# A change to a kernel

A Trainium2 kernel in raw Bass. Each change is traced through the code before it is run; then its result is given, and at the end why.

## The inputs

The reference program's inputs, by name, type and shape:

~~~text
x: float32 [32, 128, 128]
ctx_1024: float32 [32, 128, 128]
mask_BxS2_ff0: float32 [32, 128]
g_xattn: float32 [1]
g_ffn: float32 [1]
L0_xattn_wq: float32 [128, 128]
L0_xattn_bq: float32 [128]
L0_xattn_wk: float32 [128, 128]
L0_xattn_bk: float32 [128]
L0_xattn_wv: float32 [128, 128]
L0_xattn_bv: float32 [128]
L0_xattn_wo: float32 [128, 128]
L0_xattn_bo: float32 [128]
L0_ffn_gate_w: float32 [128, 8]
L0_ffn_w1: float32 [8, 128, 512]
L0_ffn_w3: float32 [8, 128, 512]
L0_ffn_w2: float32 [8, 512, 128]
~~~

## The kernel

This version passes the check below. Parts that the changes do not touch are left out, as marked.

~~~python
from contextlib import ExitStack
import numpy as np
import concourse.bass as bass
from concourse import mybir
P = 128
F32 = mybir.dt.float32
BF16 = mybir.dt.bfloat16
I32 = mybir.dt.int32
U32 = mybir.dt.uint32
ALU = mybir.AluOpType
ACT = mybir.ActivationFunctionType
AX = mybir.AxisListType
# ... lines 13 to 17 left out
def build(nc, x, ctx_in, mask_in, g_xattn, g_ffn, wq, bq, wk, bk, wv, bv, wo, bo, gate_w, w1, w3, w2, out):
    B, S, D = x.shape
    E, _, F = w1.shape
    assert S == P and D == P
    DK = D // H
    T = B * S
    GB = 4
    NG = B // GB
    GT = GB * S
    FC = F // P
    SCALE = float(1.0 / np.sqrt(DK))
# ... lines 29 to 35 left out
    assert WINDOW == QUART and 2 * GLOBAL == QUART and ROWS_K + PARTS <= WIN_AT[1] and ROWS_X <= P
# ... lines 37 to 41 left out
    NT = 2 * T // P + E - 1
    CAP = T + P
    XW = D + 2
    X_IDX, X_GATE = D, D + 1
    XE = D + E + 1
    X_MEAN = XE - 1
# ... lines 48 to 54 stand in the diff
    with ExitStack() as stack:
        def sb(name, shape, dt=F32):
            return stack.enter_context(nc.sbuf_tensor(name, shape, dt))
        def sem(name):
            return stack.enter_context(nc.semaphore(name))
# ... lines 60 to 66 left out
        stats = sb_early("stats", [P, B, 6])
        mv = sb_early("mv", [P, B, 2])
        rstd = sb_early("rstd", [P, B])
        std_x = sb_early("std_x", [P, B])
        shift = sb_early("shift", [P, B])
        cg = sb_early("cg", [P, 2, GB, D])
        xn = sb_early("xn", [P, 2, GB, D])
        xnT = sb_early("xnT", [P, 2, GT])
        ctxT = sb_early("ctxT", [P, 2, GT])
        qkf = sb_early("qkf", [P, 2, 2, GT])
        early.close()
# ... lines 78 to 84 stand in the diff
        tile_e = sb("tile_e", [P, NT], I32)
        stays = sb("stays", [P, NT])
        behind = sb("behind", [P, NT], I32)
        tile_r = sb("tile_r", [P, NT], I32)
        assert E == NG and 2 * PARTS * GT * 2 == (2 * F + FC * D) * 4
        EW = 2 * F + FC * D
        w_sb_all = sb("w_all", [P, E, EW])
        parts = w_sb_all[:].bitcast(BF16).rearrange("p g (n t) -> p g n t", t=GT)
        ident = sb("ident", [P, P])
# ... lines 94 to 102 left out
        iota_t = sb("iota_t", [P, NT])
        ones_s = sb("ones_s", [P, 2 * E])
# ... lines 105 to 110 stand in the diff
        wo_x = sb("wo_x", [P, XE])
        bo_x = sb("bo_x", [P, XE])
        gate_c = sb("gate_c", [P, E + 1])
        minus_mean = sb("minus_mean", [P, P])
        w_by_dim = {n: sb(f"w_by_dim_{n}", [P, D]) for n in ("q", "k")}
# ... lines 116 to 119 left out
        bv_row = sb("bv_row", [P, D])
        oT = sb("oT", [P, 2 * P])
        gates = sb("gates", [P, 2])
        tg = sb("tg", [P, 2])
        mrow = sb("mrow", [B, S])
# ... lines 125 to 130 stand in the diff
        rsplit = sb("rsplit", [P, 2, P // H, H])
        upper = rsplit[:].bitcast(BF16).rearrange("p u a (h w) -> p u a h w", w=2)
# ... lines 133 to 140 left out
        small_loaded = sem("small_loaded")
        WEIGHTS = 4
# ... lines 143 to 148 stand in the diff
        gates_ready = sem("gates_ready")
        xn_written = sem("xn_written")
# ... lines 151 to 186 left out
        def ctx_at(g):
# ... lines 188 to 190 left out
            return pT[:].rearrange("p h s -> p (h s)")[:, (slot - 2) * GT:(slot - 1) * GT]\
                .rearrange("p (b d) -> p b d", d=D)
# ... lines 193 to 207 left out
        def ps_qk(g, u):
            if isinstance(g, int) and g == NG - 1:
                return ps2[:, 0:2]
            return ps2[:, 2:4] if u == 0 else ps1
        def part(g, n):
            return parts[:, g, n:2 * PARTS - n:2 * PARTS - 1 - 2 * n]
        def project_sync(sp):
            x_v = x.rearrange("b s d -> s b d")
            def load_x(i):
                n = B // XCH
# ... lines 218 to 249 left out
        def window_rows(pool):
# ... lines 251 to 275 left out
            pool.affine_select(out=span, in_=span, compare_op=ALU.is_ge, fill=0.0, base=-QUART,
                               pattern=[[0, QUART]], channel_multiplier=1).then_inc(win_ready, 1)
# ... lines 278 to 283 stand in the diff
            for m in (ident, ident_b):
                pool.affine_select(out=m[:], in_=m[:], compare_op=ALU.not_equal, fill=1.0, base=0,
                                   pattern=[[-1, P]], channel_multiplier=1).then_inc(ident_ready, 1)
            window_rows(pool)
            pool.memset(minus_mean[:], -1.0 / D).then_inc(mean_ready, 1)
            pool.memset(gate_c[:, E:E + 1], -1.0 / D).then_inc(mean_ready, 1)
            pool.wait_ge(proj_loaded, 16 * PROJ)
            for n, scale in (("q", SCALE), ("k", 1.0)):
                pool.tensor_scalar(w_by_dim[n][:].rearrange("p (d h) -> p d h", h=H),
                                   w_sb[n][:].rearrange("p (h d) -> p d h", d=DK), scale, 0.0, ALU.mult, ALU.add)\
                    .then_inc(by_dim_ready, 1)
            pool.memset(va[:, :, :, DK:VW], 1.0)
# ... lines 296 to 303 left out
            def last_part(g):
                pool.wait_ge(split1, g * 2 + 2)
                pool.tensor_tensor(part(g, 2), qkf[:, g % 2], part(g, 1), ALU.subtract).then_inc(parts_ready, 1)
            pool.memset(wmask[:], 0.0).then_inc(pool_step, 1)
            pool.memset(tri[:], 1.0).then_inc(pool_step, 1)
# ... lines 309 to 314 stand in the diff
            pool.wait_ge(pool_step, 5)
            pool.memset(to_next[:, E - 1:E], -float((E - 1) * EW))
            pool.memset(to_next[:, 2 * E - 1:2 * E], 0.0)
            pool.memset(starts[:, 2 * E:2 * E + 1], float(E * CAP))
# ... lines 319 to 328 left out
            for t, pattern, base, mult in ((iota_e, [[1, E]], 0, 0), (cap_e, [[CAP, E]], 0, 0),
                                           (iota_t, [[1, NT]], 0, 0), (idx_f, [[0, 2], [S, GB]], 0, 1)):
                pool.iota(t[:], pattern, base=base, channel_multiplier=mult, allow_small_or_imprecise_dtypes=True)
            for g in range(NG - 2):
                if g == 1:
# ... lines 334 to 342 stand in the diff
                .then_inc(proj_loaded, 16)
            def std(i):
                n = B // XCH
                act.wait_ge(var_ready, i + 1)
                nc.scalar.activation(std_x[:, i * n:(i + 1) * n], mv[:, i * n:(i + 1) * n, 1], ACT.Sqrt)\
                    .then_inc(std_ready, 1)
            act.dma_start(wo_x[:, 0:D], wo).then_inc(router_loaded, 16)
            act.dma_start(bo_x[:, 0:D], bo.partition_broadcast(P)).then_inc(router_loaded, 16)
# ... lines 351 to 358 left out
            def copy_turned(g, u):
                act.wait_ge(ctx_turned, g + 1)
                nc.scalar.copy(ctxT[:, u], ps2[:, 1]).then_inc(turned_copied, 1)
                act.wait_ge(xn_turned, g + 1)
                nc.scalar.copy(xnT[:, u], ps2[:, 0]).then_inc(turned_copied, 1)
# ... lines 364 to 369 left out
            def normalise(g, u):
                act.wait_ge(shift_ready, g // 2 + 1)
                if g >= 2:
                    act.wait_ge(xn_turned, g - 1)
                for j in range(GB):
                    b = g * GB + j
                    nc.scalar.activation(xn[:, u, j], xs[:, b], ACT.Identity, bias=shift[:, b:b + 1],
                                         scale=rstd[:, b:b + 1]).then_inc(xn_written, 1)
            normalise(0, 0)
            normalise(1, 1)
# ... lines 380 to 383 left out
            nc.scalar.copy(gate_c[:, 0:E], psy[:, 0:E]).then_inc(router_ready, 1)
            nc.scalar.copy(oT[:], psy[:, P:3 * P]).then_inc(router_ready, 1)
            copy_turned(1, 1)
            normalise(2, 0)
# ... lines 388 to 392 left out
            normalise(3, 1)
# ... lines 394 to 396 left out
            normalise(4, 0)
# ... lines 398 to 400 left out
            for g in range(3, NG - 2):
                copy_turned(g + 1, (g + 1) % 2)
                normalise(g + 2, g % 2)
# ... lines 404 to 406 left out
        def project_vector(dve):
            def statistics(i):
                n = B // XCH
# ... lines 410 to 416 left out
                nc.vector.tensor_scalar(mv[:, i * n:(i + 1) * n, 1], mv[:, i * n:(i + 1) * n, 1], EPS, None,
                                        ALU.add).then_inc(var_ready, 1)
            def invert(i):
                n = B // XCH
# ... lines 421 to 436 left out
            def bias_v(g):
                dve.wait_ge(v_done, g + 1)
                nc.vector.tensor_tensor(
# ... lines 440 to 442 left out
                    ALU.add).then_inc(v_copied, 1)
            def split(g, u):
# ... lines 445 to 454 left out
                nc.vector.tensor_copy(part(g, 1), qkf[:, u]).then_inc(split1, 1)
# ... lines 456 to 475 left out
        def project_tensor(pe):
            def turn(g, u, between=None):
# ... lines 478 to 489 left out
            def project(g, u):
# ... lines 491 to 496 left out
                if not (isinstance(g, int) and g == 0):
# ... lines 498 to 502 left out
            def turn_router():
                pe.wait_ge(router_loaded, 16 * ROUTER)
                pe.wait_ge(mean_ready, 2)
                nc.tensor.matmul(psy[:, 0:E], ident[:], gate_sb[:], start=True, stop=False)
                nc.tensor.matmul(psy[:, 0:E], minus_mean[:], gate_sb[:], start=False, stop=True)
                nc.tensor.transpose(psy[:, P:2 * P], wo_x[:, 0:D], ident[:])
                nc.tensor.transpose(psy[:, 2 * P:3 * P], bo_x[:, 0:D], ident[:]).then_inc(router_turned, 1)
            def project_gates(g, u):
                pe.wait_ge(router_ready, 2)
                if not (isinstance(g, int) and g == 0):
# ... lines 513 to 518 left out
            turn(0, 0, turn_router)
            turn(1, 1)
            pe.wait_ge(proj_loaded, 16 * PROJ)
            pe.wait_ge(by_dim_ready, 2)
            for g in range(NG - 2):
                project(g, g % 2)
                project_gates(g, g % 2)
                turn(g + 2, g % 2)
# ... lines 527 to 531 left out
        squares = sb("squares", [P, D])
# ... lines 533 to 543 left out
        ed = sb("ed", [P, GB])
        ed1 = sb("ed1", [P, GB])
# ... lines 546 to 567 left out
        res_done = sem("res_done")
# ... lines 569 to 572 left out
        xr_ready = sem("xr_ready")
        xr_copied = sem("xr_copied")
        choice_step = sem("choice_step")
# ... lines 576 to 581 stand in the diff
        oh_summed = sem("oh_summed")
        gates_written = sem("gates_written")
        pos_ready = sem("pos_ready")
        rows_ready = sem("rows_ready")
        scattered = [sem(f"scattered{u}") for u in range(2)]
        AHEAD = 3
        UNROLL = 2 * GB
        LOOPS = B // UNROLL - 2
# ... lines 590 to 595 left out
        class At:
            def __init__(self, it, c):
# ... lines 598 to 603 left out
                self.turn = it * (UNROLL // GB // 2) + c // GB // 2
                self.known = isinstance(it, int)
            def plus(self, n):
                return At(self.it, self.c + n)
            def exists(self):
                return not self.known or 0 <= self.b < B
            def is_past(self, n):
                return not self.known or self.b >= n
        def batches(eng, step):
            for c in range(UNROLL):
                step(At(0, c))
            with eng.Fori(1, 1 + LOOPS) as it:
                for c in range(UNROLL):
                    step(At(it, c))
            for c in range(UNROLL):
                step(At(B // UNROLL - 1, c))
        class Group:
            def __init__(self, at, less):
# ... lines 622 to 624 left out
                self.known = at.known
            def exists(self):
                return not self.known or 0 <= self.g < NG
            def is_past(self, n):
                return not self.known or self.g >= n
        def route(at, phase):
            g = Group(at, 1)
            return g if at.j == phase and g.exists() else None
        def stand_alone(eng):
            eng.sem_inc(wait_passed[eng is nc.gpsimd], 1)
        AFTER = At(B // UNROLL - 1, UNROLL)
        LAST = Group(AFTER, 1)
        LATE = 18
        COUNTED = B - 2 * GB
        BEGUN = NG - 2
        PLANNING = tuple(COUNTED + n for n in range(1, 5))
        def begin_sums(sp, groups, n):
            sp.wait_ge(res_done, groups.stop * GB)
# ... lines 643 to 645 left out
        def attend_sync(sp):
            def load_weights(e, n):
# ... lines 648 to 655 left out
                else:
                    to = w_sb_all[:, e, 2 * F:].rearrange("p (c d) -> p c d", d=D)
# ... lines 658 to 680 left out
        def attend_tensor(pe, project_group, project_gates):
# ... lines 682 to 685 left out
            def score_max(at, banks=range(NB)):
                col = at.j * S
                if at.j % 2 == 0 and 0 in banks:
                    pe.wait_ge(qk_loaded[at.u][at.j // 2], at.turn * (16 * LOADS) + 16 * LOADS)
# ... lines 690 to 698 left out
            def turn_max(at):
                pe.wait_ge(npart_ready, at.b + 1)
                if at.is_past(3) and (r := route(at.plus(-3), 2)):
                    pe.wait_ge(rank_taken, r.g + 1)
                if at.known and at.b == COUNTED + 3:
# ... lines 704 to 706 left out
                if at.is_past(4):
                    pe.wait_ge(res_done, at.b - 3)
                elif at.known and at.b == 0:
                    pe.wait_ge(router_ready, 4)
                nc.tensor.transpose(ps_np, rsplit[:, at.c % 2].rearrange("p a h -> p (a h)"), ident[:])\
# ... lines 712 to 738 left out
            def turn_values(at):
                pe.wait_ge(oT_ready, at.b + 1)
                for n in range(2):
                    ins = nc.tensor.transpose(psm[:, n * P:(n + 1) * P], oT[:, n * P:(n + 1) * P], ident[:])
                ins.then_inc(o_turned, 1)
            def turn_attn(at):
                pe.wait_ge(attn_ready, at.b + 1)
                if at.is_past(1):
                    pe.wait_ge(res_done, at.b)
                if at.plus(3).exists():
                    pe.wait_ge(npT_ready, at.b + 4)
                nc.tensor.transpose(ps_aT, attn[:].rearrange("p h d -> p (h d)"), ident[:]).then_inc(attn_turned, 1)
            def project(at, before=None):
                pe.wait_ge(attnT_ready, at.b + 1)
                if before:
                    before()
# ... lines 755 to 767 left out
                pe.wait_ge(oh_summed, groups + 1)
                nc.tensor.matmul(ps_l[:, 0:E], ones_b[:], oh_sum[:], start=True, stop=True).then_inc(counted, 1)
# ... lines 770 to 778 stand in the diff
                    pe.wait_ge(rank_taken, NG - 1)
                    pe.wait_ge(res_done, B)
                    ranks(LAST)
                elif t == 9:
                    pe.wait_ge(rank_taken, NG)
                    count(NG)
            def step(at):
                last, ahead = at.plus(-1), at.plus(AHEAD)
                if at.exists():
                    score(at)
                if at.is_past(1) and last.exists():
                    turn_values(last)
                if ahead.exists():
# ... lines 792 to 797 stand in the diff
                    score_max(ahead, range(2, 3))
                if at.is_past(1) and last.exists():
                    turn_attn(last)
# ... lines 801 to 804 left out
                if at.is_past(1) and last.exists():
                    if (r := route(at, 2)):
                        project(last, lambda: ranks(r))
                    elif at.known and at.b == COUNTED:
                        project(last, lambda: count(EARLY))
                    else:
                        project(last)
# ... lines 812 to 828 left out
            return after, late
        def attend_scalar(act, first_part):
            def copy_max(at):
# ... lines 832 to 834 left out
                nc.scalar.copy(npT[:, at.c % 2], ps_np_upper[0:PARTS * H]).then_inc(npT_ready, 1)
# ... lines 836 to 846 left out
            def copy_values(at):
                act.wait_ge(pv_done, at.b + 1)
                nc.scalar.copy(oT[:], psm[:, 0:2 * P]).then_inc(oT_ready, 1)
            def copy_attn(at):
                act.wait_ge(attn_turned, at.b + 1)
                nc.scalar.copy(attnT[:], ps_aT).then_inc(attnT_ready, 1)
            def norm_rows(r, half):
                act.wait_ge(r_pool, r.g * 3 + 3)
                for j in range(half * (GB // 2), (half + 1) * (GB // 2)):
                    nc.scalar.activation(xr[:, r.u, 0, j, 0:D], xs[:, r.g * GB + j], ACT.Identity,
                                         bias=shift2[:, j:j + 1], scale=rstd2[:, j:j + 1]).then_inc(xr_ready, 1)
            def copy_choice(r):
                act.wait_ge(xr_ready, (r.g + 1) * GB)
                nc.scalar.copy(xr[:, r.u, 1, :, 0:D], xr[:, r.u, 0, :, 0:D]).then_inc(xr_copied, 1)
            def square(at):
                if at.is_past(1):
                    act.wait_ge(squared, at.b)
                act.wait_ge(res_done, at.b + 1)
                nc.scalar.activation(squares[:], xs[:, at.b], ACT.Square, bias=xs_all[:, at.b, X_MEAN:XE],
                                     accum_out=var2[:, at.u, at.j:at.j + 1]).then_inc(squared, 1)
            def odds(r):
                act.wait_ge(gap_ready, r.g + 1)
                nc.scalar.activation(ed[:], ed[:], ACT.Exp).then_inc(odds_ready, 1)
            def step(at):
                last, ahead = at.plus(-1), at.plus(AHEAD)
                if at.is_past(1) and last.exists():
                    copy_values(last)
# ... lines 874 to 876 left out
                if (r := route(at, 3)):
                    odds(r)
# ... lines 879 to 884 stand in the diff
                    norm_rows(r, 0)
                if (r := route(at, 3)):
                    norm_rows(r, 1)
                    copy_choice(r)
                if at.is_past(2):
# ... lines 890 to 908 stand in the diff
            nc.scalar.copy(wo_x[:, D:XE], psy[:, 0:E + 1]).then_inc(router_ready, 1)
            nc.scalar.copy(bo_x[:, D:XE], psy[:, P:P + E + 1]).then_inc(router_ready, 1)
# ... lines 911 to 914 left out
            return after, late
        def attend_vector(dve, bias_v, split, take_gates):
# ... lines 917 to 924 left out
            def residual(at):
# ... lines 926 to 928 left out
                nc.vector.scalar_tensor_tensor(out=xs_all[:, at.b], in0=ps_y, scalar=tg[:, 0:1], in1=xs_all[:, at.b],
                                               op0=ALU.mult, op1=ALU.add).then_inc(res_done, 1)
# ... lines 931 to 942 left out
            def normalise(at):
                dve.wait_ge(o_turned, at.b + 1)
                nc.vector.reciprocal(rden[:], ps_on[:, :, DK]).then_inc(rden_ready, 1)
                dve.wait_ge(rden_ready, at.b + 1)
                nc.vector.tensor_tensor(attn[:], ps_on[:, :, 0:DK], rden[:].unsqueeze(2).to_broadcast([P, H, DK]),
                                        ALU.mult).then_inc(attn_ready, 1)
            gbe = [P, GB, E]
            kgbe = [P, 2, GB, E]
            def choose(r, part):
                before = r.g * (2 * GB + 3)
                if part == 0:
                    nc.vector.tensor_copy(lg[:], xs_all[:, bass.ds(r.g * GB, GB), D:D + E]).then_inc(choice_step, 1)
                    dve.wait_ge(choice_step, before + 1)
# ... lines 956 to 958 left out
                elif part == 1:
                    dve.wait_ge(choice_step, before + GB + 1)
# ... lines 961 to 965 left out
                    nc.vector.tensor_tensor(ed[:], top[:, :, 1], top[:, :, 0], ALU.subtract).then_inc(choice_step, 1)
                else:
                    dve.wait_ge(choice_step, before + 2 * GB + 2)
# ... lines 969 to 971 left out
                    dve.wait_ge(choice_step, before + 2 * GB + 3)
                    nc.vector.tensor_tensor(ohb[:], oh[:, 0], oh[:, 1], ALU.add).then_inc(oh_ready, 1)
            def scale_gap(r):
                dve.wait_ge(r_pool, r.g * 3 + 2)
                nc.vector.tensor_tensor(ed[:], ed[:], rstd2[:], ALU.mult).then_inc(gap_ready, 1)
            def take_ranks(r):
                dve.wait_ge(ranked, r.g + 1)
                nc.vector.tensor_tensor(rank[:], ps_l.rearrange("p (b e) -> p b e", e=E),
                                        cap_e[:].unsqueeze(1).to_broadcast(gbe), ALU.add).then_inc(rank_taken, 1)
                dve.wait_ge(rank_taken, r.g + 1)
            def places(r, part):
                if part == 0:
                    nc.vector.tensor_tensor(tmp[:], oh[:], rank[:].unsqueeze(1).to_broadcast(kgbe), ALU.mult)
                    nc.vector.tensor_reduce(new_oh[:], ohb[:].rearrange("p b e -> p e b"), AX.X, ALU.add)\
                        .then_inc(place_step, 1)
                elif part == 1:
                    dve.wait_ge(place_step, r.g * 4 + 1)
                    nc.vector.tensor_reduce(posf[:], tmp[:], AX.X, ALU.add).then_inc(place_step, 1)
                    nc.vector.tensor_tensor(oh_sum[:], oh_sum[:], new_oh[:], ALU.add).then_inc(oh_summed, 1)
                else:
                    dve.wait_ge(odds_ready, r.g + 1)
                    nc.vector.tensor_scalar(ed1[:], ed[:], 1.0, None, ALU.add).then_inc(place_step, 1)
                    dve.wait_ge(place_step, r.g * 4 + 3)
                    nc.vector.reciprocal(ed1[:], ed1[:]).then_inc(place_step, 1)
            def step(at):
# ... lines 997 to 1010 stand in the diff
                    if part == 2:
                        split_max(ahead if ahead.exists() else None, out)
                        if (r := route(at, 2)):
                            take_ranks(r)
                            scale_gap(r)
                        if at.known and at.b == COUNTED:
                            dve.wait_ge(counted, 1)
                            nc.vector.tensor_copy(cnt[:], ps_l[:, 0:E]).then_inc(count_taken, 1)
                    if chosen:
                        choose(chosen, part)
                    if placed:
                        places(placed, part)
                if at.known and at.b in PLANNING:
                    plan_sure(dve, PLANNING.index(at.b))
            def after(part):
                if part == 0:
                    normalise(AFTER.plus(-1))
                else:
                    residual(AFTER.plus(-1))
            def late(t):
                if 2 <= t <= 4:
                    choose(LAST, t - 2)
                elif t == 6:
# ... lines 1034 to 1040 stand in the diff
            split(NG - 2, 0)
            bias_v(NG - 2)
            take_gates(NG - 2)
# ... lines 1044 to 1054 left out
            return after, late
        def attend_gpsimd(pool, last_part):
            def add_bias(g):
                rows = xs_all[:, bass.ds(g * GB, GB)]
                pool.tensor_tensor(rows, rows, bo_x[:].unsqueeze(1).to_broadcast([P, GB, XE]), ALU.add)\
                    .then_inc(bias_added, 1)
            def copy_v(at):
# ... lines 1062 to 1064 left out
                pool.tensor_copy(vst[:, at.c % 2].rearrange("p i (s w) -> p (i s) w", w=VS)[:, :, 0:VW],
                                 va[:, at.b]).then_inc(vst_ready, 1)
            def route_std(r):
                pool.wait_ge(squared, (r.g + 1) * GB)
                stand_alone(pool)
                pool.tensor_scalar(rstd2[:], var2[:, r.u], 1.0 / D, EPS, ALU.mult, ALU.add).then_inc(r_pool, 1)
                pool.wait_ge(r_pool, r.g * 3 + 1)
                pool.tensor_tensor(rstd2[:], rstd2[:], minus_half[:], ALU.pow).then_inc(r_pool, 1)
# ... lines 1073 to 1075 left out
            def route_tokens(r):
                pool.tensor_copy(xr_u[:, r.u, :, :, X_IDX], idx_f[:]).then_inc(rows_ready, 1)
                pool.wait_ge(rows_ready, r.g * 2 + 1)
                stand_alone(pool)
# ... lines 1080 to 1087 stand in the diff
                    .then_inc(gates_written, 1)
                pool.wait_ge(gates_written, r.g * 2 + 1)
                stand_alone(pool)
                pool.tensor_tensor(xr[:, r.u, 1, :, X_GATE], xr[:, r.u, 0, :, X_GATE], ed[:], ALU.mult)\
                    .then_inc(gates_written, 1)
            def scatter(r, rows):
# ... lines 1094 to 1098 left out
                for n in rows:
                    j, k = n // 2, n % 2
                    pool.indirect_dma_start(
                        out=rows_d, out_offset=bass.IndirectOffsetOnAxis(ap=pos[:, r.u, k, j:j + 1], axis=0),
                        in_=xr[:, r.u, k, j], in_offset=None).then_inc(scattered[r.u], 16)
# ... lines 1104 to 1109 left out
            def step(at):
                sent = Group(at, 2)
                if at.plus(1).exists():
                    copy_v(at.plus(1))
                if at.known and at.b + 1 < NG:
                    add_bias(at.b + 1)
                if (r := route(at, 2)):
                    route_std(r)
                    route_tokens(r)
                if at.known and at.b == 2:
                    padding_rows()
                if sent.exists():
                    if at.j == 0:
                        place_rows(sent)
                    scatter(sent, (range(0, 2), range(2, 5), range(5, 7), range(7, 8))[at.j])
                if at.j == 3 and sent.exists() and (not at.known or sent.g + 2 < NG):
                    pool.wait_ge(scattered[sent.u], sent.half * (2 * GB * 16) + 2 * GB * 16)
# ... lines 1127 to 1133 left out
            pool.tensor_scalar(bo_x[:], bo_x[:], tg[:, 0:1], 0.0, ALU.mult, ALU.add).then_inc(pool_step, 1)
            pool.wait_ge(pool_step, 9)
            add_bias(0)
            def late(t):
                n = t - (LATE - 2 * GB)
                if t < GB:
# ... lines 1140 to 1145 stand in the diff
                place_rows(Group(AFTER, 2))
                scatter(Group(AFTER, 2), range(GB))
                route_std(LAST)
                route_tokens(LAST)
            batches(pool, step)
            return after, late
# ... lines 1152 to 1163 left out
        assert SURE < NT and (NT - SURE) * 2 * E <= GT * H // 4
# ... lines 1165 to 1175 left out
        def tiles_of(dve, rounding):
            plan_then(dve, nc.vector.tensor_scalar(cnt_f[:], cnt[:], float(rounding), None, ALU.add))
# ... lines 1178 to 1180 left out
        def run_ends(dve, n):
            plan_then(dve, nc.vector.tensor_tensor_scan(run_end[:, 0:n], ones_s[:, 0:n], runs[:, 0:n], 0.0,
                                                        ALU.mult, ALU.add))
            plan_then(dve, nc.vector.scalar_tensor_tensor(out=jump[:, 0:n], in0=runs[:, 0:n], scalar=-float(P),
                                                          in1=starts[:, 1:n + 1], op0=ALU.mult, op1=ALU.add))
            plan_then(dve, nc.vector.tensor_tensor(jump[:, 0:n], jump[:, 0:n], starts[:, 0:n], ALU.subtract))
        def place_tiles(dve, lo, hi, n, part):
            shape = [P, hi - lo, n]
            is_past, by = (t[:, 0:(hi - lo) * n].rearrange("p (t n) -> p t n", n=n) for t in (past, past_by))
            if part == 0:
# ... lines 1191 to 1194 left out
            elif part == 1:
                plan_then(dve, nc.vector.tensor_reduce(tile_ef[:, lo:hi], by, AX.X, ALU.add))
# ... lines 1197 to 1200 left out
                plan_then(dve, nc.vector.tensor_scalar(stays[:, at:hi], stays[:, at:hi], -16.0, 16.0,
                                                       ALU.mult, ALU.add))
                plan_then(dve, nc.vector.tensor_copy(behind[:, at:hi], stays[:, at:hi]))
            elif part == 2:
                plan_then(dve, nc.vector.tensor_tensor(by, is_past, jump[:, 0:n].unsqueeze(1).to_broadcast(shape),
                                                       ALU.mult))
            else:
                plan_then(dve, nc.vector.tensor_reduce(tile_f[:, lo:hi], by, AX.X, ALU.add))
                plan_then(dve, nc.vector.scalar_tensor_tensor(out=tile_f[:, lo:hi], in0=iota_t[:, lo:hi],
                                                              scalar=float(P), in1=tile_f[:, lo:hi],
                                                              op0=ALU.mult, op1=ALU.add))
                nc.vector.tensor_copy(tile_r[:, lo:hi], tile_f[:, lo:hi]).then_inc(planned, 1)
                dve.wait_ge(planned, 1 if lo == 0 else 2)
        def plan_sure(dve, part):
            if part == 0:
                dve.wait_ge(count_taken, 1)
                tiles_of(dve, 0)
            elif part == 1:
                plan_then(dve, nc.vector.tensor_copy(runs[:, 0:E], nt_f[:]))
                plan_then(dve, nc.vector.tensor_copy(starts[:, 0:E], cap_e[:]))
                plan_then(dve, nc.vector.scalar_tensor_tensor(out=starts[:, E:2 * E], in0=nt_f[:], scalar=float(P),
                                                              in1=cap_e[:], op0=ALU.mult, op1=ALU.add))
                run_ends(dve, E)
            else:
                dve.wait_ge(scored, (B - GB) * NB)
                for n in range(2 * part - 4, 2 * part - 2):
                    place_tiles(dve, 0, SURE, E, n)
        def plan_rest(dve, part):
            if part == 0:
                dve.wait_ge(counted, 2)
                plan_then(dve, nc.vector.tensor_copy(cnt[:], ps_l[:, 0:E]))
                plan_then(dve, nc.vector.tensor_tensor(end_f[:], cnt[:], cap_e[:], ALU.add))
                nc.vector.tensor_copy(end_i[:], end_f[:]).then_inc(end_ready, 1)
            elif part == 1:
                tiles_of(dve, P - 1)
            elif part == 2:
                plan_then(dve, nc.vector.tensor_tensor(runs[:, E:2 * E], nt_f[:], runs[:, 0:E], ALU.subtract))
                run_ends(dve, 2 * E)
            elif part <= 6:
                place_tiles(dve, SURE, NT, 2 * E, part - 3)
# ... lines 1241 to 1250 left out
        xg_u = xg[:].bitcast(U32)
# ... lines 1252 to 1255 left out
        xg_loaded = [sem(f"xg_loaded{u}") for u in range(RING)]
        xg_turned = sem("xg_turned")
        xgT_ready = sem("xgT_ready")
        gate_done = sem("gate_done")
        up_done = sem("up_done")
        w13_ready = sem("w13_ready")
        silu_done = sem("silu_done")
# ... lines 1263 to 1275 stand in the diff
                for c in range(lo, lo + RING):
                    step(it * RING + c, c % RING, it + c // RING)
            for t in range(lo + turns * RING, hi):
                step(t, t % RING, t // RING)
        def expert(eng, t):
# ... lines 1281 to 1287 stand in the diff
                w_sb_all[:].rearrange("p e f -> p (e f)")[:, bass.ds(expert(dve, t), 2 * F)])\
                .then_inc(w13_ready, 1)
        def experts_sync(sp):
# ... lines 1291 to 1297 stand in the diff
                sp.wait_ge(scattered[u], len(range(u, EARLY, 2)) * (2 * GB * 16))
            for t in range(RING):
                load(t, t, 0)
            begin_sums(sp, range(BEGUN, NG), 1)
            tiles(sp, load, RING, SURE)
            plan_sync(sp)
            tiles(sp, load, SURE, NT)
# ... lines 1305 to 1307 left out
        def copy_out(eng, half):
            rows = out.rearrange("b s d -> (b s) d")
            at = slice(half * (T // 2), (half + 1) * (T // 2))
# ... lines 1311 to 1322 stand in the diff
                for n, (bank, done) in enumerate(((ps_a, gate_done), (ps_b, up_done))):
                    for c in range(FC):
                        ins = nc.tensor.matmul(bank[u % 2][:, c * P:(c + 1) * P], w13[:, u % 2, n, c * P:(c + 1) * P],
                                               xgT[:], start=True, stop=True)
                    ins.then_inc(done, 1)
            def down(t, u, at):
                pe.wait_ge(hid_ready, t + 1)
                pe.wait_ge(yt_ready, t + 1)
                for c in range(FC):
                    ins = nc.tensor.matmul(ps_d, hidT[:, u % 2, c * P:(c + 1) * P],
                                           w_sb_all[:].rearrange("p e f -> p (e f)")[:, bass.ds(at + 2 * F + c * D, D)],
                                           start=(c == 0), stop=(c == FC - 1))
                ins.then_inc(down_done, 1)
            def step(t, u, turn):
# ... lines 1337 to 1358 stand in the diff
            tiles(pe, step, LATE, NT - 1)
            before, own = expert(pe, NT - 2), expert(pe, NT - 1)
# ... lines 1361 to 1393 stand in the diff
            step(NT - 1, (NT - 1) % RING, (NT - 1) // RING)
            scale_out(NT - 1, (NT - 1) % RING, (NT - 1) // RING)
            wait_sent(act)
            copy_out(act, 1)
        def experts_vector(dve, after, late):
            def gated(t, u, turn):
# ... lines 1400 to 1403 left out
            def step(t, u, turn):
                gated(t, u, turn)
                copy_weights(dve, t + 2, u)
            after(0)
            gated(0, 0, 0)
            copy_weights(dve, 2, 0)
            after(1)
            late(0)
            for t in range(1, LATE):
                step(t, t % RING, t // RING)
                late(t)
            tiles(dve, step, LATE, NT - 2)
            for t in range(NT - 2, NT):
# ... lines 1417 to 1435 stand in the diff
            pool.wait_ge(sum_begun[1], 16 * (NG - BEGUN))
            for t in range(LATE):
                send(t, t % RING, t // RING)
                late(t)
            pool.wait_ge(planned, 2)
            tiles(pool, send, LATE, NT)
            wait_sent(pool)
        with nc.Block() as block:
# ... lines 1444 to 1449 left out
            def _(pe):
                last_groups = project_tensor(pe)
                after, late = attend_tensor(pe, *last_groups)
                experts_tensor(pe, after, late)
            @block.scalar
            def _(act):
                last_groups = project_scalar(act)
                after, late = attend_scalar(act, last_groups)
                experts_scalar(act, after, late)
            @block.vector
            def _(dve):
                last_groups = project_vector(dve)
                after, late = attend_vector(dve, *last_groups)
                experts_vector(dve, after, late)
            @block.gpsimd
            def _(pool):
                last_groups = project_gpsimd(pool)
                after, late = attend_gpsimd(pool, last_groups)
                experts_gpsimd(pool, after, late)
# ... lines 1469 to 1471 left out
def kernel(**inputs):
# ... lines 1473 to 1476 left out
    for name in _INS:
        a = np.ascontiguousarray(inputs[name])
# ... lines 1479 to 1485 left out
~~~

## The check

Each version is built for the chip and then run in the instruction-level simulator with its race detector on. The run must end, and the outputs must be finite and agree with the reference within bounds. A version can fail by a data race, a semaphore race, a deadlock, NaN or inf, wrong values, a read of memory that it has not written, or a refusal by the build. The simulator fills memory that was never written with NaN and refuses most reads of bytes that still belong to an earlier tile. The race detector takes semaphore waits and drains, with what follows from them, as order. Queue order serves between TensorE's matmuls and transposes, except in the row-tile case below; on another engine it does not order a compute instruction's write after an earlier compute instruction's read, whatever the distance. It also counts as data races, when nothing orders them, two engines on one PSUM bank and 32-partition quadrant, reads included; two matmuls from different row tiles of one tiling mode into one bank and quadrant; and two Pool instructions in which different Q7 cores both read or both write the same 16 partitions, the cores being counted from each operand's start partition. A wait on an engine's compute instruction covers its earlier compute instructions. Most reads of SBUF or PSUM bytes last written under another tensor's name are refused, padding included.

## Change 1, to the kernel above

~~~diff
--- before.py
+++ after.py
@@ -48,7 +48,7 @@
     EARLY = NG - 3
     SURE = -((E * (P - 1) - 2 * EARLY * GT) // P)
     RING = 12
-    YRING = 4
+    SENDS = 4
     mask_d = nc.dram_tensor("mask_parts_scratch", (PARTS, T), BF16, kind="Internal").ap()
     rows_d = nc.dram_tensor("expert_rows_scratch", (E * CAP + E * P, XW), F32, kind="Internal").ap()
     z_d = nc.dram_tensor("sums_scratch", (T + 2 * E * P, D), F32, kind="Internal").ap()
@@ -78,7 +78,6 @@
         fill = sb("fill", [P, 2 * E, XW])
         xr = sb("xr", [P, 2, 2, GB, XW])
         xg = sb("xg", [P, RING, XW])
-        yt = sb("yt", [P, YRING, D])
         xgT = sb("xgT", [P, P])
         tile_f = sb("tile_f", [P, NT])
         tile_ef = sb("tile_ef", [P, NT])
@@ -105,6 +104,8 @@
         to_next = sb("to_next", [P, 2 * E])
         starts = sb("starts", [P, 2 * E + 1])
         minus_half = sb("minus_half", [P, GB])
+        euler = sb("euler", [P, GB])
+        warm = sb("warm", [P, 2])
         xs_all = sb("xs", [P, B, XE])
         xs = xs_all[:, :, 0:D]
         w_sb = {n: sb(f"w_{n}", [P, D]) for n in ("q", "k", "v")}
@@ -125,6 +126,7 @@
         mres = sb("mres", [B, S])
         mpart = sb("mpart", [B, PARTS, S], BF16)
         va = sb("va", [P, B, H, VW])
+        yt = va[:].rearrange("p b h w -> p (b h w)")[:, 0:RING * D].rearrange("p (u d) -> p u d", d=D)
         qs = [sb(f"qs{u}", [P, H, GT], BF16) for u in range(2)]
         ks = [sb(f"ks{u}", [P, H, GT], BF16) for u in range(2)]
         pT = sb("pT", [P, H, S])
@@ -143,6 +145,7 @@
         w_loaded = [sem(f"w_loaded{u}") for u in range(WEIGHTS)]
         ctx_loaded = [sem(f"ctx_loaded{g}") for g in range(NG)]
         ident_ready = sem("ident_ready")
+        warm_ready = sem("warm_ready")
         pool_step = sem("pool_step")
         var_ready = sem("var_ready")
         std_ready = sem("std_ready")
@@ -278,6 +281,7 @@
             for n, value in enumerate((1.0, -1.0)):
                 pool.memset(signs[:, n], value).then_inc(win_ready, 1)
         def project_gpsimd(pool):
+            pool.memset(warm[:, 0:1], 1.0).then_inc(warm_ready, 1)
             pool.memset(ident[:], 0.0).then_inc(pool_step, 1)
             pool.memset(ident_b[:], 0.0).then_inc(pool_step, 1)
             pool.wait_ge(pool_step, 2)
@@ -309,6 +313,7 @@
             pool.memset(ones_b[:], 1.0)
             pool.memset(ones_s[:], 1.0)
             pool.memset(minus_half[:], -0.5)
+            pool.memset(euler[:], float(np.e))
             pool.memset(to_next[:], float(EW)).then_inc(pool_step, 1)
             pool.memset(rsplit[:], 0.0)
             pool.memset(oh_sum[:], 0.0)
@@ -334,9 +339,13 @@
                     pool.memset(vst[:], 0.0).then_inc(vst_zeroed, 1)
                 last_part(g)
             return last_part
+        def load_table(act, function):
+            act.wait_ge(warm_ready, 1)
+            nc.scalar.activation(warm[:, 1:2], warm[:, 0:1], function)
         def project_scalar(act):
             for n, src in (("q", wq), ("k", wk), ("v", wv)):
                 act.dma_start(w_sb[n][:], src).then_inc(proj_loaded, 16)
+            load_table(act, ACT.Sqrt)
             act.dma_start(bq_col[:], bq.rearrange("(h d a) -> d h a", d=DK, a=1), allow_slow_non_contiguous=True)\
                 .then_inc(proj_loaded, 16)
             act.dma_start(bk_col[:], bk.rearrange("(h d a) -> d h a", d=DK, a=1), allow_slow_non_contiguous=True)\
@@ -576,6 +585,7 @@
         place_step = sem("place_step")
         gap_ready = sem("gap_ready")
         odds_ready = sem("odds_ready")
+        last_step = sem("last_step")
         oh_ready = sem("oh_ready")
         ranked = sem("ranked")
         rank_taken = sem("rank_taken")
@@ -770,9 +780,9 @@
             def after(part):
                 if part == 0:
                     turn_values(AFTER.plus(-1))
-                elif part == 2:
+                elif part == 1:
                     turn_attn(AFTER.plus(-1))
-                elif part == 3:
+                else:
                     project(AFTER.plus(-1))
             def late(t):
                 if t == 5:
@@ -792,6 +802,8 @@
                     score_max(ahead, range(0, 2))
                 if at.plus(2).exists():
                     turn_max(at.plus(2))
+                if at.known and at.b == B - 1:
+                    turn_rows(pe, 0, 0, 0)
                 if at.exists():
                     values(at, 0)
                 if ahead.exists():
@@ -879,6 +891,10 @@
                 if at.plus(2).exists():
                     copy_max(at.plus(2))
                     load_max(at.plus(2))
+                if at.known and at.b == B - 1:
+                    copy_rows(act, 0)
+                    copy_attn(last)
+                    return
                 if at.is_past(1) and last.exists():
                     copy_attn(last)
                 if (r := route(at, 2)):
@@ -890,19 +906,23 @@
                     square(at.plus(-2))
             def after(part):
                 if part == 0:
+                    load_table(act, ACT.Silu)
                     copy_values(AFTER.plus(-1))
-                    square(AFTER.plus(-2))
+                elif part == 1:
+                    norm_rows(route(AFTER.plus(-1), 3), 1)
+                    copy_choice(route(AFTER.plus(-1), 3))
                 else:
                     copy_attn(AFTER.plus(-1))
             def late(t):
                 if t == 1:
+                    square(AFTER.plus(-3))
+                    square(AFTER.plus(-2))
+                elif t == 2:
                     square(AFTER.plus(-1))
                 elif t in (3, 4):
                     norm_rows(LAST, t - 3)
                 elif t == 5:
                     copy_choice(LAST)
-                elif t == 7:
-                    odds(LAST)
             first_part(NG - 2, 0)
             first_part(NG - 1, 1)
             act.wait_ge(router_turned, 2)
@@ -997,14 +1017,15 @@
                 last, ahead = at.plus(-1), at.plus(AHEAD)
                 out = last if at.is_past(1) and last.exists() else None
                 chosen, placed = route(at, 1), route(at, 3)
-                if out:
-                    normalise(out)
                 if at.known and at.b == B - 1:
                     for loaded in w_loaded:
                         dve.wait_ge(loaded, 16 * 3 * E // WEIGHTS)
                     dve.wait_ge(scored, (B - GB) * NB)
-                    for t in range(2):
-                        copy_weights(dve, t, t)
+                    copy_weights(dve, 0, 0)
+                if out:
+                    normalise(out)
+                if at.known and at.b == B - 1:
+                    copy_weights(dve, 1, 1)
                 for part, banks in enumerate((range(0, 1), range(1, 3), range(3, NB))):
                     if ahead.exists():
                         take_max(ahead, banks)
@@ -1034,7 +1055,7 @@
                     take_ranks(LAST)
                     scale_gap(LAST)
                 elif t == 8:
-                    for part in range(3):
+                    for part in range(2):
                         places(LAST, part)
                 elif t >= 10:
                     plan_rest(dve, t - 10)
@@ -1080,8 +1101,14 @@
                 pool.tensor_scalar(idx_f[:], idx_f[:], float(GT), 0.0, ALU.add, ALU.add).then_inc(rows_ready, 1)
                 pool.wait_ge(rows_ready, r.g * 2 + 2)
                 stand_alone(pool)
+            def last_odds():
+                pool.wait_ge(gap_ready, NG)
+                pool.tensor_tensor(ed[:], euler[:], ed[:], ALU.pow).then_inc(last_step, 1)
+                pool.wait_ge(last_step, 1)
+                pool.tensor_scalar(ed1[:], ed[:], 1.0, -1.0, ALU.add, ALU.pow).then_inc(last_step, 1)
+                pool.wait_ge(last_step, 2)
             def place_rows(r):
-                pool.wait_ge(place_step, r.g * 4 + 4)
+                pool.wait_ge(place_step, r.g * 4 + (2 if r is LAST else 4))
                 stand_alone(pool)
                 pool.tensor_copy(pos[:, r.u], posf[:]).then_inc(pos_ready, 1)
                 pool.tensor_scalar(xr[:, r.u, 0, :, X_GATE], ed1[:], tg[:, 1:2], 0.0, ALU.mult, ALU.add)\
@@ -1140,6 +1167,7 @@
                     scatter(Group(AFTER, 2), (GB + t,))
                 if n >= 0:
                     if n == 0:
+                        last_odds()
                         place_rows(LAST)
                     scatter(LAST, (n,))
             def after():
@@ -1263,13 +1291,13 @@
         hid_ready = sem("hid_ready")
         down_done = sem("down_done")
         yt_ready = sem("yt_ready")
-        sent = [sem(f"sent{u}") for u in range(YRING)]
+        sent = [sem(f"sent{u}") for u in range(SENDS)]
         out_stored = sem("out_stored")
         ps_a, ps_b = (ps2[:, 0], ps2[:, 2]), (ps2[:, 1], ps2[:, 3])
         def ps_x(t):
             return ps1[:, 0, P:2 * P] if isinstance(t, int) and t < 2 else psm[:, 0:P]
         ps_d = ps1[:, 0, 0:D]
-        assert RING % YRING == 0 and YRING % 2 == 0 and NT > 2 * RING
+        assert RING % SENDS == 0 and RING % 2 == 0 and NT > 2 * RING
         def tiles(eng, step, lo, hi):
             turns = (hi - lo) // RING
             with eng.Fori(0, turns) as it:
@@ -1281,7 +1309,7 @@
             return eng.value_load(tile_e[0:1, t:t + 1] if isinstance(t, int) else tile_e[0:1, bass.ds(t, 1)],
                                   min_val=0, max_val=(E - 1) * EW)
         def sent_before(u, turn):
-            return turn * (RING // YRING) + u // YRING
+            return turn * (RING // SENDS) + u // SENDS
         def copy_weights(dve, t, u):
             nc.vector.tensor_copy(
                 w13[:, u % 2].rearrange("p n f -> p (n f)"),
@@ -1291,7 +1319,7 @@
             def load(t, u, turn):
                 row = sp.value_load(tile_r[0:1, bass.ds(t, 1)], min_val=0, max_val=E * CAP + (E - 1) * P)
                 if not (isinstance(t, int) and t < RING):
-                    sp.wait_ge(sent[u % YRING], sent_before(u, turn - 1) * 16 + 16)
+                    sp.wait_ge(sent[u % SENDS], sent_before(u, turn - 1) * 16 + 16)
                 sp.dma_start(xg[:, u], rows_d[bass.ds(row, P)]).then_inc(xg_loaded[u], 16)
             sp.wait_ge(planned, 1)
             for u in range(2):
@@ -1311,12 +1339,12 @@
             eng.dma_start(rows[at].rearrange("(p r) d -> p (r d)", p=P), z_d[at].rearrange("(p r) d -> p (r d)", p=P))\
                 .then_inc(out_stored, 16)
         def wait_sent(eng):
-            for u in range(YRING):
-                eng.wait_ge(sent[u], 16 * len(range(u, NT, YRING)))
+            for u in range(SENDS):
+                eng.wait_ge(sent[u], 16 * len(range(u, NT, SENDS)))
+        def turn_rows(pe, t, u, turn):
+            pe.wait_ge(xg_loaded[u], turn * 16 + 16)
+            nc.tensor.transpose(ps_x(t), xg[:, u, 0:D], ident[:]).then_inc(xg_turned, 1)
         def experts_tensor(pe, after, late):
-            def turn_rows(t, u, turn):
-                pe.wait_ge(xg_loaded[u], turn * 16 + 16)
-                nc.tensor.transpose(ps_x(t), xg[:, u, 0:D], ident[:]).then_inc(xg_turned, 1)
             def up(t, u):
                 pe.wait_ge(xgT_ready, t + 1)
                 pe.wait_ge(w13_ready, t + 1)
@@ -1337,22 +1365,20 @@
                 before = expert(pe, t - 1)
                 up(t, u)
                 c = u + 1
-                turn_rows(t + 1, c % RING, turn + c // RING)
+                turn_rows(pe, t + 1, c % RING, turn + c // RING)
                 down(t - 1, u - 1, before)
             for loaded in w_loaded:
                 pe.wait_ge(loaded, 16 * 3 * E // WEIGHTS)
             pe.wait_ge(planned, 1)
             pe.wait_ge(exp_done, 2 * B)
-            turn_rows(0, 0, 0)
             up(0, 0)
+            turn_rows(pe, 1, 1, 0)
             after(0)
-            turn_rows(1, 1, 0)
+            up(1, 1)
             after(1)
-            up(1, 1)
+            turn_rows(pe, 2, 2, 0)
+            down(0, 0, expert(pe, 0))
             after(2)
-            turn_rows(2, 2, 0)
-            down(0, 0, expert(pe, 0))
-            after(3)
             for t in range(2, LATE):
                 step(t, t % RING, t // RING)
                 late(t)
@@ -1361,33 +1387,36 @@
             up(NT - 1, (NT - 1) % RING)
             down(NT - 2, (NT - 2) % RING, before)
             down(NT - 1, (NT - 1) % RING, own)
+        def copy_rows(act, t):
+            act.wait_ge(xg_turned, t + 1)
+            nc.scalar.copy(xgT[:], ps_x(t)).then_inc(xgT_ready, 1)
         def experts_scalar(act, after, late):
-            def copy_rows(t):
-                act.wait_ge(xg_turned, t + 1)
-                nc.scalar.copy(xgT[:], ps_x(t)).then_inc(xgT_ready, 1)
             def gate(t, u):
                 act.wait_ge(gate_done, t + 1)
                 nc.scalar.activation(act_s[:, u % 2], ps_a[u % 2], ACT.Silu).then_inc(silu_done, 1)
             def scale_out(t, u, turn):
                 act.wait_ge(down_done, t + 1)
-                if not (isinstance(t, int) and t < YRING):
-                    act.wait_ge(sent[u % YRING], sent_before(u, turn) * 16)
-                nc.scalar.activation(yt[:, u % YRING], ps_d, ACT.Copy, scale=xg[:, u, X_GATE:X_GATE + 1])\
+                if not (isinstance(t, int) and t < RING):
+                    act.wait_ge(sent[u % SENDS], sent_before(u, turn - 1) * 16 + 16)
+                nc.scalar.activation(yt[:, u], ps_d, ACT.Copy, scale=xg[:, u, X_GATE:X_GATE + 1])\
                     .then_inc(yt_ready, 1)
             def step(t, u, turn):
                 gate(t, u)
                 if not (isinstance(t, int) and t == NT - 1):
-                    copy_rows(t + 1)
+                    copy_rows(act, t + 1)
                 if not (isinstance(t, int) and t == 0):
                     scale_out(t - 1, (u - 1) % RING, turn + (u - 1) // RING)
             act.sem_inc(yt_ready, 1)
-            copy_rows(0)
             after(0)
-            copy_rows(1)
             gate(0, 0)
+            copy_rows(act, 1)
             after(1)
-            late(0)
-            for t in range(1, LATE):
+            gate(1, 1)
+            after(2)
+            copy_rows(act, 2)
+            scale_out(0, 0, 0)
+            late(1)
+            for t in range(2, LATE):
                 step(t, t % RING, t // RING)
                 late(t)
             tiles(act, step, LATE, NT - 1)
@@ -1417,19 +1446,21 @@
                 gated(t, t % RING, 0)
         def experts_gpsimd(pool, after, late):
             def send(t, u, turn):
+                if not (isinstance(t, int) and t < SENDS):
+                    pool.wait_ge(sent[u % SENDS], sent_before(u, turn) * 16)
                 if not (isinstance(t, int) and t == 0):
                     extra = pool.value_load(behind[0:1, t:t + 1] if isinstance(t, int) else
                                             behind[0:1, bass.ds(t, 1)], min_val=0, max_val=16)
-                    for d in range(1, YRING):
+                    for d in range(1, SENDS):
                         if not (isinstance(t, int) and t < d):
-                            before = turn * (RING // YRING) + (u - d) // YRING
-                            pool.wait_ge(sent[(u - d) % YRING],
-                                         16 if isinstance(t, int) and t - d < YRING else extra + before * 16)
+                            before = turn * (RING // SENDS) + (u - d) // SENDS
+                            pool.wait_ge(sent[(u - d) % SENDS],
+                                         16 if isinstance(t, int) and t - d < SENDS else extra + before * 16)
                 pool.wait_ge(yt_ready, t + 2)
                 stand_alone(pool)
                 pool.indirect_dma_start(
                     out=z_d, out_offset=bass.IndirectOffsetOnAxis(ap=xg_u[:, u, X_IDX:X_IDX + 1], axis=0),
-                    in_=yt[:, u % YRING], in_offset=None, compute_op=ALU.add).then_inc(sent[u % YRING], 16)
+                    in_=yt[:, u], in_offset=None, compute_op=ALU.add).then_inc(sent[u % SENDS], 16)
             after()
             pool.wait_ge(planned, 1)
             pool.wait_ge(sum_begun[0], 16 * BEGUN)
~~~

### Trace

1. Hunks, in the diff's order.
 - YRING becomes SENDS, still 4.
 - The SBUF tensor `yt` [P, 4, D] is removed from just after `xg`.
 - `euler` [P, 4] and `warm` [P, 2] are added.
 - `yt` becomes a 12-slot view of `va`.
 - Semaphore `warm_ready`; memsets of `warm` and `euler`; `load_table` on ScalarE.
 - Semaphore `last_step`.
 - PE `after` is renumbered, and `turn_rows(pe, 0, 0, 0)` moves into step B-1.
 - ScalarE: `copy_rows(act, 0)` and an early return in step B-1; half 1 of the norm moves to `after(1)`; squares move to `late`; the last `odds` is removed.
 - DVE: `copy_weights(dve, 0, 0)` goes before `normalise`; the last `places` loses part 2.
 - Pool: `last_odds`, and a new `place_step` threshold for LAST.
 - `sent`, `scale_out`, `send` and `wait_sent` are rewritten for 12 `yt` slots and 4 semaphores.

2. `last_odds`. DVE's `scale_gap(LAST)` raises `gap_ready` to NG, and Pool waits for that. `euler` is set before the `to_next` memset, the fifth `pool_step` increment (ident 1, ident_b 2, wmask 3, tri 4, to_next 5), and Pool waits for 5. The first power writes `ed`, `last_step` 1 is awaited, `ed1` is written, and 2 is awaited. `tensor_tensor` with `ALU.pow` on Pool already stands in `route_std`, all in SBUF. e^gap and (1+e^gap)^-1 are the same odds as before.

3. `place_step` for LAST. Parts 0 and 1 raise it once each, so LAST ends at g*4+2, the new threshold. `late` passes the object LAST itself, so `r is LAST` holds, while `Group(AFTER, 2)` is group NG-2 and keeps +4. Pool's earlier read of `ed1` is covered by `pool.wait_ge(gates_written, r.g * 2 + 1)`. This closes.

4. Sends. Slot u is reused after 12 tiles. Tile 12 (u=0, turn=1) waits for `sent[0]` ≥ `sent_before(0,0)*16+16` = 16, which is tile 0's send. In `send`, tile 4 waits for `sent_before(4,0)*16` = 16 on `sent[0]`, so one semaphore never has two sends in flight. Tile 12 waits for 48, after tiles 0, 4 and 8. The counts agree.

5. `yt` over `va`. The view takes 12*128 = 1536 floats, all under the name `va`. The first `scale_out` waits for `down_done` 1, which comes after PE's last `project`, hence after the last `pv_done`. Pool's `copy_v` signals `vst_ready`; PE's wait on it lies in omitted lines. No fault shows here.

6. `warm`. The Pool memset precedes `warm_ready`, and ScalarE waits for it. The second write of column 1 comes after many cross-engine round trips. It closes if `warm`'s address is free at that time, which raises the question of what removing a tensor from this place does to addresses.

7. The `sb_early` tensors are closed by `early.close()`, so later `sb` tensors reuse their bytes while the program still uses the early names at run time. Which later tensors land there depends on sizes.
 - Shape facts: `part(g, n)` pairs slots {0,5}, {1,4}, {2,3}, so PARTS = 3. GT = 512. `2 * PARTS * GT * 2` = 6144 = 3F*4 gives F = 512.
 - E = NG = B/4 and B is a multiple of 8, so E is even. E = 4 gives SURE = 5, below RING. E = 16 would need H ≥ 14 from the `(NT - SURE) * 2 * E` assert, and `w_all`, `xs`, `va`, `qs` and `ks` alone would then exceed 208 KiB. E = 8, B = 32, NT = 71 fits.

8. Early bytes per partition: stats 768, mv 256, rstd, std_x and shift 128 each, for 1408. Then cg 4096, xn 4096, xnT 4096, ctxT 4096, qkf 8192. The end is 25984, with `qkf` at 17792 to 25984. Further early tensors in the omitted lines would only push the end up.

9. Bytes of the later tensors up to `w_all`, in printed order.
 - Before: fill 16*130*4 = 8320, xr 8320, xg 6240, yt 2048, xgT 512, then tile_f, tile_ef, tile_e, stays, behind and tile_r at 284 each = 1704. The sum is 27144, beyond 25984, so `w_all` was clear of the early region.
 - After: 27144 - 2048 = 25096, below 25984. `w_all` now begins 888 bytes inside `qkf`. Rounding each tensor to 32 bytes gives 25120, and to 128 bytes 25728; both still overlap. The printed lines run without a gap from `fill` to `w_all`.

10. Does the overlap matter in time? `parts` is a bitcast view of `w_all`, filled during projection. The first 888 bytes of `w_all` are the head of slot 0 of `parts[:, 0]`, that is `part(0, 0)`. The last 888 bytes of `qkf` are the tail of `qkf[:, 1, 1]`, used by odd groups.
 - Trip g=0: `qkf[:, 0]` is filled, and from it come `part(0, 1)` and, by Pool, `part(0, 2)`.
 - Trip g=1: `qkf[:, 1]` is filled, overwriting the head of `part(0, 0)`. Groups 3, 5 and 7 do so again.
 - Group 0's parts must last until a DMA loads them for `score_max` (`qk_loaded`). That DMA needs Pool's `parts_ready`, which comes after `split1` reaches 2 and a two-input subtract over 1024 elements. The Trainium skill puts a two-input Pool operation at about twice VectorE's time.

11. The load of group 0 therefore most likely finds bytes last written as `qkf`, which the simulator refuses. If the DMA runs earlier, its read and the `qkf` write of group 1 have no order in the printed lines, which would be a data race. The load's own waits are in omitted lines. Either way group 0's query or key parts are lost.

12. Remaining places. `turn_rows(pe, 0, 0, 0)` uses `ps1[:, 0, P:2 * P]` and waits for `xg_loaded`; `copy_rows(act, 0)` waits for `xg_turned`. The ScalarE return in step B-1 drops half 1, the choice copy and a square, and these reappear in `after(1)` and `late(1)`. Its dropped `odds` call is not printed as restored, but lines 874 to 878 precede the return, so it still runs.

13. Weighing: the send counts and odds close. The removal of `yt` shifts `w_all` under `qkf`, which is still live, and corrupts `part(0, 0)` early in the run. The forecast is a refused read of bytes belonging to another tensor, with a race as the near alternative.

Verdict before the run: it reads memory that it has not written, or goes out of bounds (chance of passing: 12 in 100).

### Result

The version was refused by the build.

~~~text
AssertionError: tensor_scalar on nc.gpsimd: op0=add and op1=pow must each be one of bypass, add, subtract, mult, max, min, is_equal, is_gt, is_ge, is_le, is_lt, the Pool engine's TENSOR_SCALAR op set (neuron-cc: NCC_IXCG966 "Instruction engine check failed (Pool)"; a bit-vector op pair is a Vector-engine-only form there, NCC_IBIR766). not_equal and the bit-vector ops run on nc.vector.tensor_scalar; divide, pow, mod and abs_max on neither engine's tensor_scalar
  line 1499, in _: experts_gpsimd(pool, after, late)
  line 1470, in experts_gpsimd: late(t)
  line 1170, in late: last_odds()
  line 1108, in last_odds: pool.tensor_scalar(ed1[:], ed[:], 1.0, -1.0, ALU.add, ALU.pow).then_inc(last_step, 1)
~~~

## Trying a fix

The message refuses `pool.tensor_scalar(ed1[:], ed[:], 1.0, -1.0, ALU.add, ALU.pow)` at line 1108: op1 `pow` is outside Pool's listed set. The change added this line in `last_odds`; step 2 cleared only the `tensor_tensor` form, which `route_std` already builds. The reciprocal needs an allowed add, a semaphore wait, then a `tensor_tensor` power with a tensor of -1.0, as `tensor_scalar` takes `pow` on neither engine. No other printed `tensor_scalar` uses `pow`. The message does not reach steps 8 to 11, whose byte counts hold on the printed lines: removing `yt` starts `w_all` at 25096, below the end of `qkf` at 25984. A 1024-byte tensor ahead of `w_all` moves it to 26120 without restoring the four-slot buffer.

~~~diff
--- before.py
+++ after.py
@@ -88,4 +88,5 @@
         assert E == NG and 2 * PARTS * GT * 2 == (2 * F + FC * D) * 4
         EW = 2 * F + FC * D
+        clear_of_early = sb("clear_of_early", [P, 2 * D])
         w_sb_all = sb("w_all", [P, E, EW])
         parts = w_sb_all[:].bitcast(BF16).rearrange("p g (n t) -> p g n t", t=GT)
@@ -106,4 +107,5 @@
         minus_half = sb("minus_half", [P, GB])
         euler = sb("euler", [P, GB])
+        minus_one = sb("minus_one", [P, GB])
         warm = sb("warm", [P, 2])
         xs_all = sb("xs", [P, B, XE])
@@ -315,4 +317,5 @@
             pool.memset(minus_half[:], -0.5)
             pool.memset(euler[:], float(np.e))
+            pool.memset(minus_one[:], -1.0)
             pool.memset(to_next[:], float(EW)).then_inc(pool_step, 1)
             pool.memset(rsplit[:], 0.0)
@@ -1106,6 +1109,8 @@
                 pool.tensor_tensor(ed[:], euler[:], ed[:], ALU.pow).then_inc(last_step, 1)
                 pool.wait_ge(last_step, 1)
-                pool.tensor_scalar(ed1[:], ed[:], 1.0, -1.0, ALU.add, ALU.pow).then_inc(last_step, 1)
+                pool.tensor_scalar(ed1[:], ed[:], 1.0, 0.0, ALU.add, ALU.add).then_inc(last_step, 1)
                 pool.wait_ge(last_step, 2)
+                pool.tensor_tensor(ed1[:], ed1[:], minus_one[:], ALU.pow).then_inc(last_step, 1)
+                pool.wait_ge(last_step, 3)
             def place_rows(r):
                 pool.wait_ge(place_step, r.g * 4 + (2 if r is LAST else 4))
~~~

Both operations now have forms that Pool already builds elsewhere, and `last_step` reaches 1, 2 and 3 with a wait for each before the next reader. `minus_one` is set before the fifth `pool_step` increment. The two new tensors take less than the 2048 bytes that the removed `yt` freed. The main risks are faults that the refusal hid: the `yt` view of `va`, the reordered last batches, and omitted waits that assumed the old order. Chance of passing: 66 in 100.

The patched version failed with a data race.

~~~text
RaceCondition: Single-core race (core 0)
READ(xs) without proper synchronization with prior op WRITE(xs) which is DVE instruction #573, but this READ is only synchronized with DVE instructions through #572.
Prior Instruction I-7917 : DVE TensorScalarPtr wait:S[out_done]>=32 out=[dt.float32@xs_set+4247:[[4384, 128], [1, 137]]] in=[dt.float32@ps_out_set+128:[[512, 128], [1, 137]], dt.float32@tg_set:[[2, 128], [1, 1]], dt.float32@xs_set+4247:[[4384, 128], [1, 137]]] op0=AluOpType.mult reverse0=False op1=AluOpType.add reverse1=False apply_transpose=False is_tensor_scalar_addr=False is_scalar_tensor_tensor=True is_tensor_tensor_scan=False negate_second_output=False  update:S[res_done]++1
Current Instruction I-7952 : DVE TensorCopy out=[dt.float32@lg_set:[[32, 128], [1, 32]]] in=[dt.float32@xs_set+3964:[[4384, 128], [137, 4], [1, 8]]]  update:S[choice_step]++1
~~~

### A second try, on top of the first

The build refusal of the first try is gone, and a race that it hid now shows. With `XE` 137, the write at 4247 is batch 31, `residual(AFTER.plus(-1))`; the read at 3964 starts at column D of batch 28 and covers batches 28 to 31, `choose(LAST, 0)`. DVE #573 is required; only #572 is covered. Before the change, ScalarE's `late(1)` ran `square(AFTER.plus(-1))`, which waits for `res_done` 32, before `gate(2)`. DVE's `gated(2, ...)` likely waits for that gate, so `late(2)` was ordered. The change moved that square to `late(2)`, behind `gate(2)`. DVE needs its own wait for `res_done` B before part 0. Placed at t == 2 in `late`, it orders all four rows and keeps the moved squares; parts 1 and 2 follow.

~~~diff
--- before.py
+++ after.py
@@ -1053,4 +1053,6 @@
                     residual(AFTER.plus(-1))
             def late(t):
+                if t == 2:
+                    dve.wait_ge(res_done, B)
                 if 2 <= t <= 4:
                     choose(LAST, t - 2)
~~~

The wait follows the residual that raises `res_done` to 32 on the same engine, so it cannot block on later work, and no increment lies beyond that count. It covers the batch 31 write before the router columns are read. The risk left is another order that the moved squares or the new tail supplied silently, such as the reuse of `ed` or of `yt` slots, which the run had not reached. Chance of passing: 72 in 100.

The patched version passed the check.

The run passed, so the patches cure the build refusal and the reported race for the check; the version was not run on a chip. The second cause guesses from left-out lines of `gated` that it waits for ScalarE's gate, as its "likely" says. `clear_of_early` was not tested alone. It gives up 1024 of the 2048 bytes that the change freed. The new wait could also stand at the end of `after(1)`.

## Why change 1 failed

The build's own rule decides the first fault: on Pool, `pow` is outside the operations that a `tensor_scalar` may take. Before the change the last odds came from ScalarE's `odds(LAST)` and DVE's `places(LAST, 2)`, so Pool needed no reciprocal.

The race has another rule. The check counts waits and drains as order, and on VectorE program order alone does not make a later read of an earlier result safe. The Trainium skill, in "VectorE: DVE Perf Modes", reports stale reads on trn2 between two consecutive instructions with no semaphore. The same measurement found one instruction between them enough to remove the stale read. Here `copy_weights` calls of `step(1)` and `step(2)` stand between the write and the read, so the added wait supplies the order that the check demands, and no stale value on a chip is shown. In the passing kernel no wait for `res_done` is printed in DVE's `late` either, so the order most likely came through another engine, by a wait in the left-out lines of `gated`. ScalarE waited for the last residual in `square(AFTER.plus(-1))` before its later gates.

On a chip. The build refuses this version, so no program exists and nothing reaches a chip.

The trace in hindsight. Step 2 went wrong. It read "`tensor_tensor` with `ALU.pow` on Pool already stands in `route_std`" and closed the whole function, though the second power is in a `tensor_scalar`. Legality was carried from one instruction form to another without a check. The printed `route_std` was a warning: it computes mult and add by `tensor_scalar`, then uses a separate `tensor_tensor` with a memset `minus_half` for the power. Step 13's claim that the odds close repeats the error.

Step 12 noted that the squares reappear later, but only asked whether the work was still done. It did not ask who had relied on the wait inside the last square. The second run showed the race that this left.

Steps 7 to 11 named a further fault, `w_all` moving under `qkf`. Their byte counts hold on the printed lines, but no run reported the overlap: the build refusal came first, and both versions that ran already had `clear_of_early`. It remains likely, not shown. Step 11 goes too far with "Either way group 0's query or key parts are lost": in its second case a load that read before group 1's write would still get them, and the fault would be the missing order alone.

Step 5 is false where it says that `down_done` 1 "comes after PE's last `project`": PE issues `down(0, 0, expert(pe, 0))` before `after(2)`, which is that `project`. Its conclusion about the last `pv_done` stands, because `after(0)` comes earlier and its `turn_values` waits for the last `oT_ready`, which ScalarE raises after waiting for the last `pv_done`.

To carry over. When a change adds a Pool `tensor_scalar` with an operation such as `pow`, check that operation for that very instruction form; its use in a Pool `tensor_tensor` elsewhere in the kernel does not make it legal there. When a change moves an instruction that waits on a semaphore, look for later work on other engines that was ordered only through that wait.
